# A change to a kernel

A Trainium2 kernel in raw Bass for eight cores. Each change is traced through the code before it is run; then its result is given, and at the end why.

## The inputs

From the reference program:

~~~python
kernel_name = 'mk_sandwich_d1_jaxref_1024_6fd208'
def setup_inputs(seed: int = 0):
    np.random.seed(seed)
    _w = jnp.asarray
    def _L0_attn_setup():
        import jax, jax.numpy as jnp
        import numpy as np
        _DENSE_LOCAL_W = 32
        _DYADIC = [48, 64, 96, 128, 192, 256, 384, 512, 768, 1024, 1536]
        OFFSETS = sorted(set(range(_DENSE_LOCAL_W + 1)) | set(_DYADIC))
        B, N, D, H = (2, 4096, 1024, 16)
        HD = D // H
        NEG = -1e+30
        def _shift(t, o):
            if o == 0:
                return t
            n = t.shape[2]
            return jnp.pad(t, ((0, 0), (0, 0), (o, 0), (0, 0)))[:, :, :n]
        key = jax.random.key(seed)
        ks = jax.random.split(key, 9)
        alphas = jnp.linspace(0.2, 2.0, H)
        delta = jnp.log1p(jnp.asarray(OFFSETS, dtype=jnp.float32))
        pos_bias = -delta[:, None] * alphas[None, :]
        return {'x': jax.random.normal(ks[0], (B, N, D), jnp.float32), 'qkv_w': jax.random.normal(ks[1], (3 * D, D), jnp.float32) * 0.02, 'qkv_b': jax.random.normal(ks[2], (3 * D,), jnp.float32) * 0.01, 'out_w': jax.random.normal(ks[3], (D, D), jnp.float32) * 0.02, 'out_b': jnp.zeros((D,), jnp.float32), 'gate_w': jax.random.normal(ks[4], (D, D), jnp.float32) * 0.02, 'gate_b': jnp.zeros((D,), jnp.float32), 'pos_bias': pos_bias, 'scale_embed': jax.random.normal(ks[5], (len(OFFSETS), HD), jnp.float32) * 0.02, 'if_gain': 1.0 + jax.random.normal(ks[6], (H,), jnp.float32) * 0.05}
    _L0_attn_in = _L0_attn_setup()
    def _L0_ffn_setup():
        import jax, jax.numpy as jnp
        import numpy as np
        OUT_FEATURES = 512
        IN_FEATURES = 512
        def _unfold_tt(G1, G2):
            W = jnp.einsum('abcd,cefg->abefdg', G1, G2)
            return W.reshape(OUT_FEATURES, IN_FEATURES)
        key = jax.random.key(seed)
        ks = jax.random.split(key, 5)
        std = np.sqrt(2.0 / IN_FEATURES).astype(np.float32)
        x = jax.random.normal(ks[0], (8, 4096, 2 * IN_FEATURES), dtype=jnp.float32)
        G1_R = jax.random.uniform(ks[1], (1, 32, 4, 32), jnp.float32, -std, std)
        G2_R = jax.random.uniform(ks[2], (4, 16, 1, 16), jnp.float32, -std, std)
        G1_I = jax.random.uniform(ks[3], (1, 32, 4, 32), jnp.float32, -std, std)
        G2_I = jax.random.uniform(ks[4], (4, 16, 1, 16), jnp.float32, -std, std)
        bias_real = jnp.zeros((OUT_FEATURES,), jnp.float32)
        bias_imag = jnp.zeros((OUT_FEATURES,), jnp.float32)
        return {'x': x, 'G1_R': G1_R, 'G2_R': G2_R, 'G1_I': G1_I, 'G2_I': G2_I, 'bias_real': bias_real, 'bias_imag': bias_imag}
    _L0_ffn_in = _L0_ffn_setup()
    _d = {
        "L0_attn_x": _L0_attn_in["x"],
        "L0_attn_qkv_w": _L0_attn_in["qkv_w"],
        "L0_attn_qkv_b": _L0_attn_in["qkv_b"],
        "L0_attn_out_w": _L0_attn_in["out_w"],
        "L0_attn_out_b": _L0_attn_in["out_b"],
        "L0_attn_gate_w": _L0_attn_in["gate_w"],
        "L0_attn_gate_b": _L0_attn_in["gate_b"],
        "L0_attn_pos_bias": _L0_attn_in["pos_bias"],
        "L0_attn_scale_embed": _L0_attn_in["scale_embed"],
        "L0_attn_if_gain": _L0_attn_in["if_gain"],
        "L0_ffn_G1_R": _L0_ffn_in["G1_R"],
        "L0_ffn_G2_R": _L0_ffn_in["G2_R"],
        "L0_ffn_G1_I": _L0_ffn_in["G1_I"],
        "L0_ffn_G2_I": _L0_ffn_in["G2_I"],
        "L0_ffn_bias_real": _L0_ffn_in["bias_real"],
        "L0_ffn_bias_imag": _L0_ffn_in["bias_imag"],
    }
    _x0 = _d["L0_attn_x"]
    _d["L0_attn_x"] = jax.random.normal(jax.random.fold_in(jax.random.key(seed), 1), (2, 8192, 1024), dtype=_x0.dtype)
    del _x0
    return _d
~~~

## The kernel

This version passes the check below.

~~~python
import contextlib
from collections import defaultdict
import numpy as np
import concourse.bass as bass
import concourse.mybir as mybir
from concourse.bass_utils import run_bass_kernel_spmd
F32 = mybir.dt.float32
F16 = mybir.dt.float16
AF = mybir.ActivationFunctionType
ALU = mybir.AluOpType
AX = mybir.AxisListType
B, N, D, H, HD = 2, 8192, 1024, 16, 64
TOK, HALO, TOT = 2048, 1536, 3584
NG = TOT // 512
NQ = TOK // 128
NU = 16
DENSE = list(range(33))
DYAD = [48, 64, 96, 128, 192, 256, 384, 512, 768, 1024, 1536]
OIDX = {o: i for i, o in enumerate(DENSE + DYAD)}
SLOT_OFF = [32 - s for s in range(33)] + [48] + \
           [256, 192, 128, 64] + [1536, 1024, 512] + [384, 96] + [768]
NS = len(SLOT_OFF)
CGROUPS = [(34, 4, 40, 2), (38, 3, 0, 16), (41, 2, 36, 9), (43, 1, 24, 1)]
LRUN, CRUN = 49, 47
WK = 112
ROW = H * WK
SKEW = ROW + 16
PIMG = 128 * 29696
NEG = -30000.0
CC = 48 + 128 + NS
ENGINES = ("sync", "tensor", "vector", "scalar", "gpsimd")
class Queues:
    def __init__(self):
        self.q = {e: [] for e in ENGINES}
        self.count = defaultdict(int)
    def op(self, eng, fn, *waits, done=True):
        tok = None
        if done:
            self.count[eng] += 1
            tok = (eng, self.count[eng])
        self.q[eng].append((fn, waits, tok, 1))
        return tok
    def dma(self, eng, slot, out, in_, *waits):
        self.count[slot] += 16
        tok = (slot, self.count[slot])
        self.q[eng].append((lambda e: e.dma_start(out=out, in_=in_), waits, tok, 16))
        return tok
    def emit(self, nc, stack):
        sems = {s: stack.enter_context(nc.semaphore("s_" + s)) for s in self.count}
        with nc.Block() as block:
            for eng in ENGINES:
                def body(e, ops=self.q[eng]):
                    seen = {}
                    for fn, waits, tok, amount in ops:
                        for w in waits:
                            if w is not None and seen.get(w[0], 0) < w[1]:
                                e.wait_ge(sems[w[0]], w[1])
                                seen[w[0]] = w[1]
                        if fn is None:
                            continue
                        ins = fn(e)
                        if tok is not None:
                            ins.then_inc(sems[tok[0]], amount)
                on_engine(block, eng)(body)
def on_engine(block, eng):
    return {"sync": block.sync, "tensor": block.tensor, "vector": block.vector,
            "scalar": block.scalar, "gpsimd": block.gpsimd}[eng]
def sv(h, off, *dims, p0=0, np_=128):
    pitch = h.shape[1]
    return bass.AP(h, p0 * pitch + off, [[pitch, np_]] + [list(d) for d in dims])
def build_program():
    nc = bass.Bass("TRN2", target_bir_lowering=False)
    t = {}
    def din(name, shape, dtype=F32):
        t[name] = nc.dram_tensor(name, shape, dtype, kind="ExternalInput")
    def dint(name, shape, dtype=F16):
        t[name] = nc.dram_tensor(name, shape, dtype, kind="Internal")
    din("xs", [TOT, D])
    for w in ("wk", "wq", "wg"):
        din(w, [4, 128, 2048])
    din("wv", [2, 128, 4096])
    din("wo", [128, 8192])
    din("consts", [128, CC])
    din("ob2", [2, D]); din("fb2", [2, D])
    din("pbm", [NU, 128, H * NS], F16)
    din("g1", [2, 4, 128, 128]); din("g2", [2, 128, 64])
    t["out"] = nc.dram_tensor("out", [TOK, D], F32, kind="ExternalOutput")
    dint("vimg", [TOT * D])
    dint("simg", [NQ * 128 * SKEW + 1024])
    dint("cimg", [NU * 128 * ROW + 1024])
    dint("plimg", [PIMG])
    dint("pcimg", [PIMG])
    dint("wbimg", [128 * 8192])
    es = contextlib.ExitStack()
    qs_ = Queues()
    op, dma = qs_.op, qs_.dma
    def sb(name, cols, dtype=F16):
        return es.enter_context(nc.sbuf_tensor(name, [128, cols], dtype))
    rk = sb("rk", 8 * TOT)
    rq = sb("rq", 8 * TOK)
    ry = sb("ry", 5 * 4096)
    rw0, rw1, rw2 = sb("rw0", 8192), sb("rw1", 8192), sb("rw2", 8192)
    rx = sb("rx", 3 * 1024, F32)
    rt = sb("rt", 2 * 1024)
    rv = sb("rv", 2 * 1024)
    rs = sb("rs", 2 * ROW)
    idb = sb("idb", 128)
    seb = sb("seb", NS)
    sel = sb("sel", 128)
    cst = sb("cst", CC, F32)
    zt = sb("zt", 1024)
    stt_ = sb("stt", 96, F32)
    smx = sb("smx", 48, F32)
    ps = es.enter_context(nc.psum_tensor("ps", [128, 4096], F32))
    ph = ps.bitcast(F16)
    kbc, qbc, gbc, vbc, hifg = (cst[:, 8 * i:8 * i + 8] for i in range(5))
    epsc = stt_[:, 95:96]
    bank = [None] * 8
    cl = dma("scalar", "cl", cst[:], t["consts"].ap())
    z0 = op("gpsimd", lambda e: e.memset(zt[:], 0.0))
    eps = op("vector", lambda e: e.memset(epsc, 1e-5))
    op("scalar", lambda e: e.activation(stt_[:, 94:95], epsc, AF.Sqrt), eps)
    def constants():
        op("vector", lambda e: e.tensor_copy(idb[:], cst[:, 48:176]), cl)
        op("vector", lambda e: e.tensor_scalar(seb[:], cst[:, 176:176 + NS], 8.0, None, ALU.mult))
        op("vector", lambda e: e.tensor_scalar(qbc, qbc, 0.125, None, ALU.mult))
        op("vector", lambda e: e.tensor_scalar(gbc, gbc, 0.5, None, ALU.mult))
        return op("vector", lambda e: e.tensor_scalar(hifg, hifg, 0.5, None, ALU.mult))
    xtok, xfree = {}, {}
    XB = [rx[:, i * 1024:(i + 1) * 1024] for i in range(3)] + [rv.bitcast(F32)[:, 0:1024]]
    XB += [rw1.bitcast(F32)[:, i * 1024:(i + 1) * 1024] for i in range(4)]
    def xr(tt):
        return XB[tt] if tt < 8 else XB[tt % 4]
    def x_load(tt):
        if tt < NG * 4:
            i = tt if tt < 8 else tt % 4
            xtok[tt] = dma("sync", f"xa{i}", xr(tt),
                           bass.AP(t["xs"], tt * 128 * D, [[D, 128], [1, D]]), xfree.get(tt))
    wkt, wqt, gts = {}, {}, []
    for i in range(8):
        x_load(i)
    def w_load(dst, name, n, *waits):
        c = 8192 // n
        return {i: dma("gpsimd", f"{name}{i}", dst[:, i * c:(i + 1) * c], t[name].ap()[i], *waits) for i in range(n)}
    def w_part(dst, name, i, *waits):
        return dma("gpsimd", f"{name}{i}", dst[:, i * 2048:(i + 1) * 2048], t[name].ap()[i], *waits)
    rqf = rq.bitcast(F32)
    GOFF = [oc * 1024 + 256 for oc in (5, 4)]
    wkt[0] = w_part(rw0, "wk", 0, xtok[0])
    wkt[1] = w_part(rw0, "wk", 1, xtok[2])
    wkt[2] = w_part(rw0, "wk", 2)
    wkt[3] = w_part(rw0, "wk", 3)
    def g_load(ri, *waits):
        gts.append((dma("gpsimd", f"ga{ri}", sv(rqf, GOFF[ri], [128, 4], [1, 128]),
                        bass.AP(t["g1"], ri * 4 * 128 * 128, [[128, 128], [128 * 128, 4], [1, 128]]), *waits),
                    dma("gpsimd", f"gb{ri}", sv(rqf, GOFF[ri] + 512, [1, 64]), t["g2"].ap()[ri])))
    for ri in range(2):
        g_load(ri)
    zeros = []
    for name in ("plimg", "pcimg"):
        o = 0
        while o < PIMG:
            n = min(128 * 4096, PIMG - o) // 128
            zeros.append((name, o, n))
            o += 128 * n
    zl = [None]
    def zero_fill(tok):
        if zeros:
            name, o, n = zeros.pop(0)
            src = sv(zt, 0, [0, n // 1024], [1, 1024])
            zl[0] = dma("scalar", "zero", bass.AP(t[name], o, [[n, 128], [1, n]]), src, z0, tok)
    AOFF, TOFF = 7 * 1024 + 256, 6 * 1024 + 256
    acc, tmp = sv(rqf, AOFF, [1, 512]), sv(rqf, TOFF, [1, 512])
    accw, tmpw = sv(rqf, AOFF, [16, 32], [1, 16]), sv(rqf, TOFF, [16, 32], [1, 16])
    W16 = [sv(rq, 2 * o + 1024, [1, 512]) for o in (AOFF, TOFF)]
    wst = {"tok": None, "free": [None, None], "n": 0}
    def w_step(k):
        ri, ic = k // 4, k % 4
        go, tk = GOFF[ri], wst["tok"]
        for c in range(4):
            a = sv(rqf, go + ic * 128 + c * 32, [1, 32], [0, 16])
            b = sv(rqf, go + 512 + c * 16, [0, 32], [1, 16])
            dst = accw if c == 0 else tmpw
            tk = op("gpsimd", lambda e, o_=dst, a_=a, b_=b: e.tensor_tensor(o_, a_, b_, ALU.mult), *gts[ri], tk)
            if c:
                tk = op("gpsimd", lambda e: e.tensor_tensor(acc, acc, tmp, ALU.add), tk)
        outs = [(1.0, [(ic, 0), (4 + ic, 1)])] if ri == 0 else \
               [(1.0, [(ic, 1)]), (-1.0, [(4 + ic, 0)])]
        last = tk
        for sign, places in outs:
            i = wst["n"] % 2
            wst["n"] += 1
            tk = op("gpsimd", lambda e, g=sign, w=W16[i]: e.tensor_scalar(w, acc, g, 0.0, ALU.mult, ALU.add),
                    last, wst["free"][i])
            for icg, oh in places:
                wst["free"][i] = dma("gpsimd", f"wb{i}", bass.AP(
                    t["wbimg"], icg * 1024 + oh * 512, [[8192, 128], [1, 512]]), W16[i], tk)
        wst["tok"] = tk
    y1t_tok, y1t_free = {}, [None, None]
    y1tok = {}
    trfree = [None]
    ysl = [(rw2, 0), (rw2, 4096)] + [(ry, i * 4096) for i in range(5)]
    def stats(src0, src1, base, *waits):
        st = [stt_[:, base:base + 6], stt_[:, base + 6:base + 12]]
        op("vector", lambda e: e.bn_stats(st[0], src0), *waits, done=False)
        b1 = op("vector", lambda e: e.bn_stats(st[1], src1))
        a = op("vector", lambda e: e.bn_aggr(stt_[:, base + 12:base + 14], stt_[:, base:base + 12]), b1)
        return a
    def ln_1(tt):
        x = xr(tt)
        base = (tt % 2) * 16
        a = stats(x[:, 0:512], x[:, 512:1024], base, xtok[tt])
        return op("scalar", lambda e: e.activation(stt_[:, base + 14:base + 15], stt_[:, base + 13:base + 14],
                                                   AF.Sqrt, bias=epsc), a, y1t_tok.get(tt - 2))
    def ln_2(tt, sq):
        x = xr(tt)
        y = rt[:, (tt % 2) * 1024:(tt % 2 + 1) * 1024]
        base = (tt % 2) * 16
        rstd, nmr, mean = (stt_[:, base + k:base + k + 1] for k in (14, 15, 12))
        r = op("vector", lambda e: e.reciprocal(rstd, rstd), sq)
        m = op("vector", lambda e: e.tensor_scalar(nmr, mean, rstd, -1.0, ALU.mult, ALU.mult), r)
        n = op("scalar", lambda e: e.activation(y, x, AF.Identity, bias=nmr, scale=rstd), m, y1t_free[tt % 2])
        y1t_tok[tt] = n
        nxt = tt + 8 if tt < 4 else tt + 4
        if nxt >= 8 and not 4 <= tt < 8:
            xfree[nxt] = n
            x_load(nxt)
    def ln_3(tt):
        g = tt // 4
        y = rt[:, (tt % 2) * 1024:(tt % 2 + 1) * 1024]
        for c in range(8):
            tp = op("tensor", lambda e, c=c: e.transpose(ph[:, 3 * 1024 + c * 128:3 * 1024 + (c + 1) * 128],
                                                         y[:, c * 128:(c + 1) * 128], idb[:]),
                    y1t_tok[tt], trfree[0], cc, done=(c == 7))
        y1t_free[tt % 2] = tp
        yt, yo = ysl[g]
        dst = sv(yt, yo + (tt % 4) * 128, [512, 8], [1, 128])
        src = sv(ph, 3 * 1024, [128, 8], [1, 128])
        trfree[0] = op("vector", lambda e: e.tensor_copy(dst, src), tp)
        y1tok[tt] = trfree[0]
    pjn, pjbanks = [0], [3]
    kev, qev = {}, {}
    vst = [None, None]
    vtok = {}
    def pj_bank():
        b = pjn[0] % pjbanks[0]
        pjn[0] += 1
        return b
    def fm_chunk(w, wt, g, oc, evict):
        b = pj_bank()
        yt, yo = ysl[g]
        for ic in range(8):
            wof = (oc // 2) * 2048 + ic * 256 + (oc % 2) * 128
            mm = op("tensor", lambda e, ic=ic, wof=wof: e.matmul(
                ps[:, b * 512:(b + 1) * 512], w[:, wof:wof + 128],
                yt[:, yo + ic * 512:yo + (ic + 1) * 512], start=(ic == 0), stop=(ic == 7)),
                wt[oc // 2], bank[b], *(y1tok[4 * g + j] for j in range(4)), done=(ic == 7))
        bank[b] = evict(ps[:, b * 512:(b + 1) * 512], mm)
        return mm
    def k_chunk(g, oc):
        def ev(src, mm):
            kev[g, oc] = op("scalar", lambda e: e.activation(
                rk[:, oc * TOT + g * 512:oc * TOT + (g + 1) * 512], src, AF.Identity, bias=kbc[:, oc:oc + 1]), mm, cc)
            return kev[g, oc]
        return fm_chunk(rw0, wkt, g, oc, ev)
    def q_chunk(g, oc):
        def ev(src, mm):
            qev[g, oc] = op("scalar", lambda e: e.activation(
                rq[:, oc * TOK + (g - 3) * 512:oc * TOK + (g - 2) * 512], src, AF.Identity,
                bias=qbc[:, oc:oc + 1], scale=0.125), mm, cc, *((wst["tok"], *wst["free"]) if g >= 4 else ()))
            return qev[g, oc]
        return fm_chunk(rw1, wqt, g, oc, ev)
    def v_chunk(tt, half, eng):
        g, s = tt // 4, tt % 2
        b = pj_bank()
        src = ps[:, b * 512:(b + 1) * 512]
        for ic in range(8):
            yt, yo = ysl[g]
            yo += ic * 512 + (tt % 4) * 128
            mm = op("tensor", lambda e, ic=ic, yo=yo: e.matmul(
                src, yt[:, yo:yo + 128], rw0[:, half * 4096 + ic * 512:half * 4096 + (ic + 1) * 512],
                start=(ic == 0), stop=(ic == 7)), wvt[half], bank[b], y1tok[tt], done=(ic == 7))
        dst = rv[:, s * 1024 + half * 512:s * 1024 + (half + 1) * 512]
        if eng == "scalar":
            bank[b] = op("scalar", lambda e: e.copy(dst, src), mm, vst[s])
        else:
            bank[b] = op("vector", lambda e: e.tensor_copy(dst, src), mm, vst[s])
        vtok[tt, half] = bank[b]
        if half == 1:
            vst[s] = dma("scalar", f"v{s}", bass.AP(t["vimg"], tt * 128 * D, [[D, 128], [1, D]]),
                         rv[:, s * 1024:(s + 1) * 1024], vtok[tt, 0], vtok[tt, 1])
            vdone[tt] = vst[s]
        return mm
    vdone, wvt = {}, {}
    qkn, rsn = [0], [0]
    rsfree = [None, None]
    sdone, cdone = {}, {}
    rstok = {}
    def qk_pair():
        b = 4 + 2 * (qkn[0] % 2)
        qkn[0] += 1
        return b
    def evict(eng, dst, src, *waits):
        if eng == "scalar":
            return op("scalar", lambda e: e.copy(dst, src), *waits)
        return op(eng, lambda e: e.tensor_copy(dst, src), *waits)
    def s_chunk(b, slot, c8, eng, mm):
        dst = sv(rs, slot * ROW + c8 * 8, [16, WK], [2, 4], [1, 2])
        src = sv(ps, b * 512, [1, WK], [WK, 4], [512, 2])
        bank[b] = bank[b + 1] = evict(eng, dst, src, mm, rsfree[slot])
        return bank[b]
    def local_chunk(qt, c8, eng):
        slot = (rsn[0] // 2) % 2
        rsn[0] += 1
        b = qk_pair()
        g = 3 + qt // 4
        n0 = qt * 128
        for hpl in range(4):
            hp = 4 * c8 + hpl
            for hb in range(2):
                for r in range(2):
                    mm = op("tensor", lambda e, hp=hp, hpl=hpl, hb=hb, r=r: e.matmul(
                        ps[hb * 64:(hb + 1) * 64, (b + r) * 512 + hpl * WK:(b + r) * 512 + (hpl + 1) * WK],
                        rq[r * 64:(r + 1) * 64, hp * TOK + n0 + hb * 64:hp * TOK + n0 + hb * 64 + 64],
                        rk[r * 64:(r + 1) * 64, hp * TOT + HALO + n0 + hb * 64 - 48:
                           hp * TOT + HALO + n0 + hb * 64 + 64],
                        start=True, stop=True, tile_position=(r * 64, hb * 64)),
                        bank[b], bank[b + 1], kev[g, hp], qev[g, hp], done=(hpl == 3 and hb == 1 and r == 1))
        rstok[c8] = s_chunk(b, slot, c8, eng, mm)
        if c8 == 1:
            for hb in range(2):
                rsfree[slot] = dma("sync", f"s{slot}",
                                   bass.AP(t["simg"], (qt * 128 + hb * 64) * SKEW, [[ROW, 64], [1, ROW]]),
                                   rs[hb * 64:(hb + 1) * 64, slot * ROW:(slot + 1) * ROW], rstok[0], rstok[1])
            sdone[qt] = rsfree[slot]
    sq = {}
    for i in range(6):
        if i < 5:
            sq[i] = ln_1(i)
        if i == 1:
            cc = constants()
        if 1 <= i < 5:
            ln_2(i - 1, sq[i - 1])
        if i >= 2:
            ln_3(i - 2)
    work = []
    for g in range(NG):
        work += [(k_chunk, g, oc) for oc in range(8)]
        if g >= 3:
            work += [(q_chunk, g, oc) for oc in range(8)]
    qk = []
    for n, (chunk, g, oc) in enumerate(work):
        tt = 4 + n // 2
        if n % 2 == 0:
            if n and tt - 1 < NG * 4:
                ln_3(tt - 1)
            if tt < NG * 4:
                ln_2(tt, sq[tt])
        elif tt + 1 < NG * 4:
            sq[tt + 1] = ln_1(tt + 1)
        mm = chunk(g, oc)
        if n % 4 == 3:
            k = n // 4
            if k < 8:
                w_step(k)
            if 1 <= k < 5:
                wqt[k - 1] = w_part(rw1, "wq", k - 1, mm, y1t_tok[3 + k])
            if k >= 3:
                zero_fill(mm)
        if chunk is k_chunk:
            lastk = mm
        elif oc == 7:
            qk += [(qt, c8) for qt in range((g - 3) * 4, (g - 2) * 4) for c8 in range(2)]
        if n % 2 == 1 and qk:
            local_chunk(*qk.pop(0), "vector")
    lastq = mm
    assert not zeros
    vst[0] = vst[1] = y1t_tok[NG * 4 - 1]
    wvt.update(w_load(rw0, "wv", 2, lastk))
    wgt = {}
    LB = [rw1[:, i * 784:(i + 1) * 784] for i in range(2)]
    CB = [rw1[:, 1568 + i * 752:1568 + (i + 1) * 752] for i in range(2)]
    PM = [rw1[:, 3072 + i * 704:3072 + (i + 1) * 704] for i in range(2)]
    PP = [rw1[:, 4480 + i * 704:4480 + (i + 1) * 704] for i in range(2)]
    QS = [rw1[:, 5888 + i * 704:5888 + (i + 1) * 704] for i in range(3)] + \
         [rt[:, i * 704:(i + 1) * 704] for i in range(2)] + [rx.bitcast(F16)[:, 4864:4864 + 704]]
    TB = [rx[:, i * 704:(i + 1) * 704] for i in range(2)]
    TH = [rx[:, 2048 + i * 512:2048 + (i + 1) * 512] for i in range(2)]
    NQS = len(QS)
    qsfree = [lastq] * NQS
    qstok = {}
    s1done, pdone, scat = {}, {}, {}
    gath = {}
    def coarse_qk(u, c8):
        slot = (rsn[0] // 2) % 2
        rsn[0] += 1
        b = qk_pair()
        for hpl in range(4):
            hp = 4 * c8 + hpl
            for k in range(2):
                for r in range(2):
                    mm = op("tensor", lambda e, hp=hp, hpl=hpl, k=k, r=r: e.matmul(
                        ps[k * 64:(k + 1) * 64, (b + r) * 512 + hpl * WK:(b + r) * 512 + (hpl + 1) * WK],
                        sv(rq, hp * TOK + 2 * u + k, [32, 64], p0=r * 64, np_=64),
                        sv(rk, hp * TOT + 2 * u + k, [32, WK], p0=r * 64, np_=64),
                        start=True, stop=True, tile_position=(r * 64, k * 64)),
                        bank[b], bank[b + 1], kev[6, 7], qev[6, 7], done=(hpl == 3 and k == 1 and r == 1))
        rstok[c8] = s_chunk(b, slot, c8, "scalar", mm)
        if c8 == 1:
            rsfree[slot] = dma("scalar", f"s{slot}", bass.AP(t["cimg"], u * 128 * ROW, [[ROW, 128], [1, ROW]]),
                               rs[:, slot * ROW:(slot + 1) * ROW], rstok[0], rstok[1])
            cdone[u] = rsfree[slot]
        return mm
    def coarse_qs(u):
        b = qk_pair()
        for hp in range(8):
            for k in range(2):
                for r in range(2):
                    mm = op("tensor", lambda e, hp=hp, k=k, r=r: e.matmul(
                        ps[k * 64:(k + 1) * 64, (b + r) * 512 + hp * NS:(b + r) * 512 + (hp + 1) * NS],
                        sv(rq, hp * TOK + 2 * u + k, [32, 64], p0=r * 64, np_=64),
                        seb[r * 64:(r + 1) * 64, :], start=True, stop=True, tile_position=(r * 64, k * 64)),
                        bank[b], bank[b + 1], cc, done=(hp == 7 and k == 1 and r == 1))
        s = u % NQS
        dst = sv(QS[s].tensor, QS[s].offset, [NS, 2], [2 * NS, 8], [1, NS])
        src = sv(ps, b * 512, [512, 2], [NS, 8], [1, NS])
        bank[b] = bank[b + 1] = qstok[u] = evict("scalar", dst, src, mm, qsfree[s])
        return mm
    def gather(v):
        s = v % 2
        for k in range(2):
            gl = dma("gpsimd", f"gl{s}",
                     sv(rw1, s * 784, [1, 16 * LRUN], p0=k * 64, np_=64),
                     bass.AP(t["simg"], (2 * v + k) * SKEW, [[32 * SKEW, 64], [1, 16 * LRUN]]),
                     *(sdone[q] for q in range(NQ)), s1done.get(v - 2), lastq)
        for k in range(2):
            gc = dma("gpsimd", f"gc{s}",
                     sv(rw1, 1568 + s * 752, [1, 16 * CRUN], p0=k * 64, np_=64),
                     bass.AP(t["cimg"], (2 * v + k) * 64 * ROW, [[SKEW, 64], [1, 16 * CRUN]]),
                     cdone[v], s1done.get(v - 2))
        gp = dma("gpsimd", f"gp{s}", PM[s], t["pbm"].ap()[v], s1done.get(v - 2), lastq)
        gath[v] = (gl, gc, gp)
    mxd, Zd, rzd = (smx[:, 16 * i:16 * i + 16] for i in range(3))
    expt = {}
    def softmax_a(v):
        s = v % 2
        L, C, T, Q = LB[s], CB[s], TB[s], QS[v % NQS]
        T3 = T.rearrange("p (h s) -> p h s", h=16)
        gl, gc, gp = gath[v]
        def logits(slot0, n, src, first):
            o_ = sv(rx, T.offset + slot0, [NS, 16], [1, n])
            q_ = sv(Q.tensor, Q.offset + slot0, [NS, 16], [1, n])
            return op("vector", lambda e: e.scalar_tensor_tensor(o_, q_, 1.0, src, ALU.add, ALU.mult),
                      *first)
        w = (gl, gc, qstok[v], pdone.get(v - 2))
        logits(0, 33, sv(rw1, L.offset + 16 * 16, [1, 16], [16, 33]), w)
        logits(33, 1, sv(rw1, L.offset, [1, 16], [16, 1]), ())
        for s0, n, p0, st in CGROUPS:
            a = logits(s0, n, sv(rw1, C.offset + p0 * 16, [1, 16], [st * 16, n]), ())
        qsfree[v % NQS] = a
        s1done[v] = op("vector", lambda e: e.tensor_tensor(T, T, PM[s], ALU.add), a, gp)
        m = op("vector", lambda e: e.tensor_reduce(mxd, T3, AX.X, ALU.max), s1done[v])
        mb = sv(smx, 0, [1, 16], [0, NS])
        d = op("vector", lambda e: e.tensor_tensor(T3, T3, mb, ALU.subtract), m)
        expt[v] = op("scalar", lambda e: e.activation(T, T, AF.Exp), d)
    def softmax_b(v):
        P_, T = PP[v % 2], TB[v % 2]
        T3 = T.rearrange("p (h s) -> p h s", h=16)
        z = op("vector", lambda e: e.tensor_reduce(Zd, T3, AX.X, ALU.add), expt[v])
        rz = op("vector", lambda e: e.reciprocal(rzd, Zd), z)
        po = P_.rearrange("p (s h) -> p s h", h=16)
        ti = sv(rx, T.offset, [1, NS], [NS, 16])
        rb = sv(smx, 32, [0, NS], [1, 16])
        pdone[v] = op("vector", lambda e: e.tensor_tensor(po, ti, rb, ALU.mult), rz, scat.get(v - 2))
    def scatter(v):
        P_ = PP[v % 2]
        sem = f"sc{v % 2}"
        for k in range(2):
            c = 2 * v + k
            dma("sync", sem, bass.AP(t["plimg"], c * SKEW + 256, [[32 * SKEW, 64], [1, 528]]),
                P_[k * 64:(k + 1) * 64, 0:528], pdone[v], zl[0])
            dma("sync", sem, bass.AP(t["plimg"], c * SKEW, [[32 * SKEW, 64], [1, 16]]),
                P_[k * 64:(k + 1) * 64, 528:544])
        for s0, n, p0, st in CGROUPS:
            scat[v] = dma("sync", sem,
                          bass.AP(t["pcimg"], v * 128 * SKEW + p0 * 16, [[SKEW, 128], [st * 16, n], [1, 16]]),
                          P_[:, s0 * 16:(s0 + n) * 16].rearrange("p (s h) -> p s h", h=16))
    CF = 0
    PR = [16384 + i * ROW for i in range(2)]
    PH = 16384 + 2 * ROW
    VB = [16384 + 3 * ROW + i * 2048 for i in range(3)]
    PT = [rv, rs]
    prfree, vbfree, ptfree, phfree = [()] * 2, [None] * 3, [None] * 2, [None] * 2
    raw, vld, pcp, ptt = {}, {}, {}, {}
    def raw_load(U, *waits):
        s, kind, idx = U % 2, "cl"[U // NU], U % NU
        img = t["plimg"] if kind == "l" else t["pcimg"]
        for half in range(2):
            raw[U] = dma("sync", f"bp{s}", sv(rk, PR[s], [1, ROW], p0=half * 64, np_=64),
                         bass.AP(img, (idx * 128 + half * 64) * SKEW, [[ROW, 64], [1, ROW]]), *prfree[s], *waits)
    def v_load(U):
        s, kind, idx = U % 3, "cl"[U // NU], U % NU
        for half in range(2):
            if kind == "l":
                src = bass.AP(t["vimg"], (HALO + idx * 128 + half * 64 - 48) * D, [[D, WK], [1, D]])
            else:
                src = bass.AP(t["vimg"], (2 * idx + half) * D, [[32 * D, WK], [1, D]])
            vld[U] = dma("sync", f"bv{s}", sv(rk, VB[s] + half * 1024, [1, 1024], np_=WK), src, vbfree[s],
                         *(vdone[tt] for tt in range(NG * 4)))
    def p_sort(U, hh, eng):
        dst = sv(rk, PH + hh * 8 * WK, [WK, 8], [1, WK])
        src = sv(rk, PR[U % 2] + hh * 8, [1, 8], [16, WK])
        pcp[U, hh] = evict(eng, dst, src, raw[U], phfree[hh])
        if hh == 1:
            prfree[U % 2] = (pcp[U, 0], pcp[U, 1])
    def p_turn(U, hh, b, eng):
        for h in range(8):
            tp = op("tensor", lambda e, h=h: e.transpose(
                bass.AP(ph, b * 1024 + h * 128, [[8192, WK], [1, 128]]),
                sv(rk, PH + (hh * 8 + h) * WK, [1, WK]), idb[:]), pcp[U, hh], bank[b], done=(h == 7))
        phfree[hh] = tp
        bank[b] = ptt[U, hh] = evict(eng, PT[U % 2][0:WK, hh * 1024:(hh + 1) * 1024],
                                     bass.AP(ph, b * 1024, [[8192, WK], [1, 1024]]), tp, ptfree[U % 2])
    def pv_unit(U, b):
        s = U % 3
        if U >= NU:
            for q in range(2):
                op("tensor", lambda e, q=q: e.matmul(
                    sv(ps, (b + q) * 512, [128, 4], [1, 32], [32, 4]), idb[:],
                    sv(rk, CF + 4 * q * TOK + 4 * (U - NU), [TOK, 4], [64, 32], [1, 4]), start=True, stop=False),
                    cpart[NU - 1], bank[b], bank[b + 1], done=False)
        for half in range(2):
            for hp in range(8):
                for r in range(2):
                    h = 2 * hp + r
                    mm = op("tensor", lambda e, h=h, hp=hp, r=r, half=half: e.matmul(
                        ps[r * 64:(r + 1) * 64, b * 512 + hp * 128 + half * 64:b * 512 + hp * 128 + half * 64 + 64],
                        sv(rk, VB[s] + half * 1024 + h * 64, [1, 64], np_=WK),
                        PT[U % 2][0:WK, h * 128 + half * 64:h * 128 + half * 64 + 64],
                        start=(U < NU), stop=(U < NU or (half == 1 and hp % 4 == 3)), tile_position=(0, r * 64)),
                        ptt[U, 0], ptt[U, 1], vld[U], bank[b], bank[b + 1], done=(hp == 7 and r == 1))
        vbfree[s] = ptfree[U % 2] = mm
        return mm
    def class_turn(U):
        b = qk_pair()
        p_turn(U, 0, b, "scalar")
        p_turn(U, 1, b + 1, "scalar")
    def class_sort(U):
        p_sort(U, 0, "vector")
        p_sort(U, 1, "vector")
    cpart = {}
    def class_pv(u):
        b = qk_pair()
        mm = pv_unit(u, b)
        src = sv(ps, b * 512, [128, 8], [1, 128])
        dst = sv(rk, CF + u * 128, [TOK, 8], [1, 128])
        bv = sv(cst, 24, [1, 8], [0, 128])
        cpart[u] = bank[b] = bank[b + 1] = op(
            "vector", lambda e: e.tensor_tensor(dst, src, bv, ALU.add), mm, lastqk)
    gslot = {3: 0, 4: 1, 5: 2, 6: 3}
    gtok, thfree, gn = {}, [None, None], [0]
    def g_chunk(g, oc):
        s = gn[0] % 2
        gn[0] += 1
        def ev(src, mm):
            th = op("scalar", lambda e: e.activation(TH[s], src, AF.Tanh, bias=gbc[:, oc:oc + 1], scale=0.5),
                    mm, thfree[s])
            dst = ry[:, gslot[g] * 4096 + oc * 512:gslot[g] * 4096 + (oc + 1) * 512]
            gtok[g, oc] = thfree[s] = op("gpsimd", lambda e: e.tensor_scalar(
                dst, TH[s], hifg[:, oc:oc + 1], hifg[:, oc:oc + 1], ALU.mult, ALU.add), th, gfree[g])
            return th
        return fm_chunk(rw2, wgt, g, oc, ev)
    XS = [rqf[:, 4096 + i * 1024:4096 + (i + 1) * 1024] for i in range(4)]
    obr, fbr = rt[:, 0:1024], rt[:, 1024:2048]
    brt = []
    def bias_rows():
        hi = rs[0:2, 2048:3072]
        z = op("gpsimd", lambda e: e.memset(rt[:], 0.0), rsfree[0], rsfree[1], qsfree[3], qsfree[4])
        a = op("gpsimd", lambda e: e.memset(sel[:], 0.0))
        a = op("gpsimd", lambda e: e.memset(sel[0:2, :], 1.0), a)
        for i, (nm, dst) in enumerate((("ob2", obr), ("fb2", fbr))):
            b = XS[i][0:2, :]
            ld = dma("gpsimd", f"br{i}", b, t[nm].ap(), lastqk)
            a = op("gpsimd", lambda e, b=b: e.tensor_copy(hi, b), ld, a)
            a = op("gpsimd", lambda e, b=b, d_=dst[0:2, :]: e.tensor_tensor(d_, b, hi, ALU.subtract), a, z)
            a = op("gpsimd", lambda e, d_=dst[0:1, :]: e.tensor_copy(d_, hi[0:1, :]), a)
        brt.append(a)
    gfree = {}
    lastqk = None
    wbl = wol = None
    gwork = [(g, oc) for g in range(3, NG) for oc in range(8)]
    def g_next(n):
        for _ in range(n):
            if gwork:
                g, oc = gwork.pop(0)
                mm = g_chunk(g, oc)
                if oc == 7:
                    gfree[g + 1] = mm
    wbig, wo_ = rw0, rq
    vwork = [(tt, half) for tt in range(NG * 4) for half in range(2)]
    bank_v, y01free = [None], []
    def v_next(n):
        for _ in range(n):
            if vwork:
                tt, half = vwork.pop(0)
                mm = v_chunk(tt, half, "scalar")
                if (tt, half) == (7, 1):
                    y01free.append(mm)
                if (tt, half) == (11, 1):
                    gfree[3] = mm
                bank_v[0] = mm
    while qk:
        local_chunk(*qk.pop(0), "vector")
        v_next(1)
    NB = 35
    for s in range(NB):
        if s < 16:
            coarse_qk(s, 0)
            v_next(1)
            coarse_qk(s, 1)
            v_next(1)
        if s < 16:
            if s >= 2:
                softmax_a(s - 2)
            lastqk = coarse_qs(s)
            if s >= 2:
                v_next(1)
            if s in (4, 6, 8, 10):
                wgt[s // 2 - 2] = w_part(rw2, "wg", s // 2 - 2, *y01free)
        elif s < 19:
            if s == 16:
                v_next(len(vwork))
                prfree[0] = prfree[1] = (lastqk,)
                vbfree[0] = vbfree[1] = vbfree[2] = lastqk
                phfree[0] = phfree[1] = lastqk
                thfree[0] = thfree[1] = qsfree[5]
                ptfree[0], ptfree[1] = vst[0], rsfree[0]
                for u in range(2):
                    raw_load(u, scat[u])
                for u in range(3):
                    v_load(u)
            g_next(2)
            if s < 18:
                softmax_a(s - 2)
            softmax_b(s - 3)
            scatter(s - 3)
            g_next(2 if s < 18 else 1)
            for i in range((s - 16) * 3, min((s - 15) * 3, 8)):
                wol = dma("gpsimd", "wol", wo_[:, i * 1024:(i + 1) * 1024],
                          bass.AP(t["wo"], i * 1024, [[8192, 128], [1, 1024]]), lastqk)
        else:
            w = s - 19
            if w == 0:
                op("scalar", None, vst[0], vst[1], rsfree[0], rsfree[1], done=False)
                op("vector", None, vst[0], vst[1], rsfree[0], rsfree[1], done=False)
                class_sort(0)
                raw_load(2, scat[2])
                class_turn(0)
                class_sort(1)
            U = w + 3
            raw_load(U, *((scat[U],) if U < NU else (scat[v] for v in range(NU))))
            if w < 13:
                g_next(1)
            class_turn(w + 1)
            class_sort(w + 2)
            class_pv(w)
            v_load(U)
            if w in (12, 13):
                wbl = dma("gpsimd", "wbl", wbig[:, (w - 12) * 4096:(w - 11) * 4096],
                          bass.AP(t["wbimg"], (w - 12) * 4096, [[8192, 128], [1, 4096]]),
                          bank_v[0], wst["free"][0], wst["free"][1])
        if s + 1 - 2 in range(NU):
            gather(s - 1)
        if s < 16 and s - 3 in range(NU):
            softmax_b(s - 3)
            scatter(s - 3)
        if s == 24:
            bias_rows()
    smlast = pdone[NU - 1]
    FO = [rx[:, i * 1024:(i + 1) * 1024] for i in range(2)]
    GA = [rw1[:, (2 + i) * 1024:(3 + i) * 1024] for i in range(2)]
    X2 = [rw1[:, (4 + i) * 1024:(5 + i) * 1024] for i in range(2)]
    XT = [rw1[:, (6 + i) * 1024:(7 + i) * 1024] for i in range(2)]
    xsl, xsfree = {}, [brt[0]] * 4
    odone = []
    pvm, gat, opm, x1t, c1t, x2t, x2f, ffm, aggt, xtt = ({} for _ in range(10))
    def sc(i, n=1):
        return stt_[:, i:i + n]
    def x_again(tt):
        if tt < NQ:
            xsl[tt] = dma("sync", f"xs{tt % 4}", XS[tt % 4],
                          bass.AP(t["xs"], (HALO + tt * 128) * D, [[D, 128], [1, D]]), xsfree[tt % 4])
    opb, ffb = {}, {}
    pjn[0], pjbanks[0] = 0, 4
    def d_pv(tt):
        pvm[tt] = pv_unit(NU + tt, 5)
    def d_gate(tt):
        g = 3 + tt // 4
        src = sv(ps, 5 * 512, [128, 8], [1, 128])
        gsrc = sv(ry, gslot[g] * 4096 + (tt % 4) * 128, [512, 8], [1, 128])
        go = GA[tt % 2].rearrange("p (a n) -> p a n", a=8)
        bank[5] = bank[6] = gat[tt] = op("vector", lambda e: e.tensor_tensor(go, src, gsrc, ALU.mult),
                                         pvm[tt], gtok[g, 7], opm.get(tt - 2), smlast)
    def proj(src, w, wrow, half, *waits):
        b = pj_bank()
        dst = ps[:, b * 512:(b + 1) * 512]
        op("tensor", lambda e: e.matmul(dst, sel[:], wrow[:, half * 512:(half + 1) * 512], start=True, stop=False),
           bank[b], brt[0], *waits, done=False)
        for ic in range(8):
            mm = op("tensor", lambda e, ic=ic: e.matmul(
                dst, src[:, ic * 128:(ic + 1) * 128], w[:, ic * 1024 + half * 512:ic * 1024 + (half + 1) * 512],
                start=False, stop=(ic == 7)), done=(ic == 7))
        return b, mm
    def d_op(tt, half):
        opb[tt, half], opm[tt] = proj(GA[tt % 2], wo_, obr, half, gat[tt], wol)
    def d_ln(tt):
        X = XS[tt % 4]
        src = [ps[:, opb[tt, h] * 512:(opb[tt, h] + 1) * 512] for h in range(2)]
        Xh = [X[:, h * 512:(h + 1) * 512] for h in range(2)]
        a = stats(src[0], src[1], 0, opm[tt])
        q = op("scalar", lambda e: e.activation(sc(14), sc(13), AF.Sqrt, bias=epsc), a)
        r = op("vector", lambda e: e.reciprocal(sc(14), sc(14)), q)
        c1 = sc(80 + tt % 4)
        for h in range(2):
            x1t[tt] = bank[opb[tt, h]] = op("vector", lambda e, h=h: e.scalar_tensor_tensor(
                Xh[h], src[h], sc(14), Xh[h], ALU.mult, ALU.add), r, xsl[tt])
        op("vector", lambda e: e.tensor_tensor(c1, sc(12), sc(14), ALU.mult), done=False)
        a = stats(Xh[0], Xh[1], 16, x1t[tt])
        q = op("scalar", lambda e: e.activation(sc(30), sc(29), AF.Sqrt, bias=epsc), a)
        r = op("vector", lambda e: e.reciprocal(sc(30), sc(30)), q)
        m = op("vector", lambda e: e.tensor_scalar(sc(31), sc(28), sc(30), -1.0, ALU.mult, ALU.mult), r)
        x2t[tt] = op("scalar", lambda e: e.activation(X2[tt % 2], X, AF.Identity, bias=sc(31), scale=sc(30)),
                     m, x2f.get(tt - 2))
    def d_tr(tt):
        for c in range(8):
            tp = op("tensor", lambda e, c=c: e.transpose(ph[:, 7 * 1024 + c * 128:7 * 1024 + (c + 1) * 128],
                                                         X2[tt % 2][:, c * 128:(c + 1) * 128], idb[:]),
                    x2t[tt], bank[7], done=(c == 7))
        x2f[tt] = tp
        bank[7] = xtt[tt] = op("scalar", lambda e: e.copy(XT[tt % 2], ph[:, 7168:8192]), tp, ffm.get(tt - 2))
    def d_ffn(tt):
        for half in range(2):
            ffb[tt, half], ffm[tt] = proj(XT[tt % 2], wbig, fbr, half, xtt[tt], wbl)
    def ff_src(tt):
        return [ps[:, ffb[tt, h] * 512:(ffb[tt, h] + 1) * 512] for h in range(2)]
    def d_fin1(tt):
        src = ff_src(tt)
        a = stats(src[0], src[1], 32, ffm[tt])
        aggt[tt] = op("scalar", lambda e: e.activation(sc(46), sc(45), AF.Sqrt, bias=epsc), a)
    def d_fin2(tt):
        r = op("vector", lambda e: e.reciprocal(sc(46), sc(46)), aggt[tt])
        m = op("vector", lambda e: e.scalar_tensor_tensor(
            sc(47), sc(44), sc(46), sc(80 + tt % 4), ALU.mult, ALU.add), r)
        m = op("vector", lambda e: e.tensor_scalar(sc(47), sc(47), -1.0, None, ALU.mult), m)
        fom[tt] = m
    def d_fo(tt):
        src, m = ff_src(tt), fom[tt]
        for h in range(2):
            fo = FO[tt % 2][:, h * 512:(h + 1) * 512]
            fot[tt] = bank[ffb[tt, h]] = op(
                "scalar", lambda e, fo=fo, h=h: e.activation(fo, src[h], AF.Identity, bias=sc(47), scale=sc(46)),
                m, fofree[tt % 2])
    fofree, fot, fom = [pdone[NU - 1]] * 2, {}, {}
    def d_out(tt):
        X = XS[tt % 4]
        a = op("gpsimd" if tt < NQ - 2 else "vector",
               lambda e: e.tensor_tensor(X, X, FO[tt % 2], ALU.add), fot[tt], x2t[tt])
        fofree[tt % 2] = a
        xsfree[tt % 4] = dma("sync", f"o{tt % 4}", bass.AP(t["out"], tt * 128 * D, [[D, 128], [1, D]]), X, a)
        odone.append(xsfree[tt % 4])
    bank[3] = trfree[0]
    for tt in range(4):
        x_again(tt)
    for s in range(NQ + 4):
        old, tr, pj = (s - 3 if 0 <= s - 3 < NQ else None, s - 2 if 0 <= s - 2 < NQ else None,
                       s - 1 if 0 <= s - 1 < NQ else None)
        if s + 3 < NQ:
            raw_load(NU + s + 3)
        if s + 1 < NQ:
            p_turn(NU + s + 1, 0, 4, "scalar")
        if s + 2 < NQ:
            p_sort(NU + s + 2, 0, "gpsimd")
        if old is not None:
            d_fin1(old)
        if s < NQ:
            d_pv(s)
            if s + 3 < NQ:
                v_load(NU + s + 3)
        if old is not None:
            d_fin2(old)
        if s < NQ:
            d_gate(s)
        if pj is not None:
            d_op(pj, 0)
        if tr is not None:
            d_tr(tr)
        if s + 1 < NQ:
            p_turn(NU + s + 1, 1, 4, "scalar")
        if s + 2 < NQ:
            p_sort(NU + s + 2, 1, "gpsimd")
        if old is not None:
            d_fo(old)
        if pj is not None:
            d_op(pj, 1)
        if pj is not None:
            d_ln(pj)
        g_next(3)
        if tr is not None:
            d_ffn(tr)
        if old is not None:
            d_out(old)
        if s >= 3:
            x_again(s + 1)
    op("sync", None, *odone[-4:], done=False)
    with nc.allow_non_contiguous_dma(reason="skewed rows"):
        qs_.emit(nc, es)
    es.close()
    return nc
def _g1(g1):
    g1 = np.asarray(g1, np.float32).reshape(32, 4, 32)
    p = np.arange(128)
    out = np.empty((4, 128, 4, 32), np.float32)
    for c in range(4):
        for ic in range(4):
            out[ic, :, c, :] = g1[:, c, ic * 8 + p // 16].T
    return out.reshape(4, 128, 128)
def _g2(g2):
    g2 = np.asarray(g2, np.float32).reshape(4, 16, 16)
    p = np.arange(128)
    out = np.empty((128, 4, 16), np.float32)
    for c in range(4):
        out[:, c, :] = g2[c, :, p % 16]
    return out.reshape(128, 64)
def _wchunks(wT, n):
    w = wT.reshape(8, 128, n, 1024 // n)
    return np.ascontiguousarray(w.transpose(2, 1, 0, 3).reshape(n, 128, 8192 // n))
def _cols(v):
    return np.ascontiguousarray(np.asarray(v, np.float32).reshape(8, 128).T)
def _build_inputs(ins):
    x = np.asarray(ins["L0_attn_x"], np.float32)
    qkv = np.asarray(ins["L0_attn_qkv_w"], np.float32)
    qkvb = np.asarray(ins["L0_attn_qkv_b"], np.float32)
    se = np.asarray(ins["L0_attn_scale_embed"], np.float32)
    pb = np.asarray(ins["L0_attn_pos_bias"], np.float32)
    sidx = [OIDX[o] for o in SLOT_OFF]
    seT = np.ascontiguousarray(se[sidx].T)
    fb = np.concatenate([np.asarray(ins["L0_ffn_bias_real"], np.float32),
                         np.asarray(ins["L0_ffn_bias_imag"], np.float32)])
    ob = np.asarray(ins["L0_attn_out_b"], np.float32)
    woT = np.asarray(ins["L0_attn_out_w"], np.float32).T
    consts = np.zeros((128, CC), np.float32)
    for i, v in enumerate((qkvb[1024:2048], qkvb[0:1024], ins["L0_attn_gate_b"], qkvb[2048:3072],
                           np.repeat(np.asarray(ins["L0_attn_if_gain"], np.float32), HD))):
        consts[:, 8 * i:8 * i + 8] = _cols(v)
    consts[0, 41] = 1.0
    consts[:, 48:176] = np.eye(128, dtype=np.float32)
    consts[:, 176:] = np.concatenate([seT, seT], axis=0)
    common = dict(
        wq=_wchunks(qkv[0:1024].T, 4), wk=_wchunks(qkv[1024:2048].T, 4),
        wv=_wchunks(qkv[2048:3072].T, 2), wg=_wchunks(np.asarray(ins["L0_attn_gate_w"], np.float32).T, 4),
        wo=np.ascontiguousarray(woT.reshape(8, 128, 1024).transpose(1, 0, 2).reshape(128, 8192)),
        ob2=np.stack([ob, ob]), fb2=np.stack([fb, fb]), consts=consts,
        g1=np.stack([_g1(ins["L0_ffn_G1_R"]), _g1(ins["L0_ffn_G1_I"])]),
        g2=np.stack([_g2(ins["L0_ffn_G2_R"]), _g2(ins["L0_ffn_G2_I"])]),
    )
    tok = (32 * np.arange(64)[None, None, :] + 2 * np.arange(NU)[:, None, None]
           + np.arange(2)[None, :, None]).reshape(NU, 128)
    in_maps = []
    for core in range(8):
        b, qq = core // 4, core % 4
        s0 = qq * TOK
        xs = np.zeros((TOT, D), np.float32)
        src = x[b, max(s0 - HALO, 0): s0 + TOK]
        xs[TOT - src.shape[0]:] = src
        pbm = np.empty((NU, 128, H, NS), np.float32)
        for s, o in enumerate(SLOT_OFF):
            ok = (s0 + tok) >= o
            pbm[:, :, :, s] = np.where(ok[:, :, None], pb[OIDX[o]][None, None, :], NEG)
        in_maps.append(dict(common, xs=xs, pbm=pbm.reshape(NU, 128, H * NS).astype(np.float16)))
    return in_maps
_prog_cache = {}
def kernel(**inputs):
    in_maps = _build_inputs(inputs)
    if "nc" not in _prog_cache:
        _prog_cache["nc"] = build_program()
    nc = _prog_cache["nc"]
    res = run_bass_kernel_spmd(nc, in_maps, core_ids=list(range(8)))
    out = np.empty((B, N, D), np.float32)
    for core in range(8):
        b, qq = core // 4, core % 4
        out[b, qq * TOK:(qq + 1) * TOK] = res.results[core]["out"]
    return out
~~~

## The check

Each version is built for the chip and then run in the instruction-level simulator with its race detector on. The run must end, and the outputs must be finite and agree with the reference within bounds. A version can fail by a data race, a semaphore race, a deadlock, NaN or inf, wrong values, a read of memory that it has not written, or a refusal by the build. The simulator fills memory that was never written with NaN and refuses most reads of bytes that still belong to an earlier tile.

## Change 1, to the kernel above

~~~diff
--- before.py
+++ after.py
@@ -200,10 +200,10 @@
     y1tok = {}
     trfree = [None]
     ysl = [(rw2, 0), (rw2, 4096)] + [(ry, i * 4096) for i in range(5)]
-    def stats(src0, src1, base, *waits):
+    def stats(src0, src1, base, *waits, second=None):
         st = [stt_[:, base:base + 6], stt_[:, base + 6:base + 12]]
         op("vector", lambda e: e.bn_stats(st[0], src0), *waits, done=False)
-        b1 = op("vector", lambda e: e.bn_stats(st[1], src1))
+        b1 = op("vector", lambda e: e.bn_stats(st[1], src1), second)
         a = op("vector", lambda e: e.bn_aggr(stt_[:, base + 12:base + 14], stt_[:, base:base + 12]), b1)
         return a
     def ln_1(tt):
@@ -690,7 +690,7 @@
         if tt < NQ:
             xsl[tt] = dma("sync", f"xs{tt % 4}", XS[tt % 4],
                           bass.AP(t["xs"], (HALO + tt * 128) * D, [[D, 128], [1, D]]), xsfree[tt % 4])
-    opb, ffb = {}, {}
+    opb, ffb, oph = {}, {}, {}
     pjn[0], pjbanks[0] = 0, 4
     def d_pv(tt):
         pvm[tt] = pv_unit(NU + tt, 5)
@@ -701,7 +701,7 @@
         go = GA[tt % 2].rearrange("p (a n) -> p a n", a=8)
         bank[5] = bank[6] = gat[tt] = op("vector", lambda e: e.tensor_tensor(go, src, gsrc, ALU.mult),
                                          pvm[tt], gtok[g, 7], opm.get(tt - 2), smlast)
-    def proj(src, w, wrow, half, *waits):
+    def proj(src, w, wrow, half, *waits, late=None):
         b = pj_bank()
         dst = ps[:, b * 512:(b + 1) * 512]
         op("tensor", lambda e: e.matmul(dst, sel[:], wrow[:, half * 512:(half + 1) * 512], start=True, stop=False),
@@ -709,15 +709,16 @@
         for ic in range(8):
             mm = op("tensor", lambda e, ic=ic: e.matmul(
                 dst, src[:, ic * 128:(ic + 1) * 128], w[:, ic * 1024 + half * 512:ic * 1024 + (half + 1) * 512],
-                start=False, stop=(ic == 7)), done=(ic == 7))
+                start=False, stop=(ic == 7)), late if ic == 4 else None, done=(ic == 7))
         return b, mm
     def d_op(tt, half):
         opb[tt, half], opm[tt] = proj(GA[tt % 2], wo_, obr, half, gat[tt], wol)
+        oph[tt, half] = opm[tt]
     def d_ln(tt):
         X = XS[tt % 4]
         src = [ps[:, opb[tt, h] * 512:(opb[tt, h] + 1) * 512] for h in range(2)]
         Xh = [X[:, h * 512:(h + 1) * 512] for h in range(2)]
-        a = stats(src[0], src[1], 0, opm[tt])
+        a = stats(src[0], src[1], 0, oph[tt, 0], second=oph[tt, 1])
         q = op("scalar", lambda e: e.activation(sc(14), sc(13), AF.Sqrt, bias=epsc), a)
         r = op("vector", lambda e: e.reciprocal(sc(14), sc(14)), q)
         c1 = sc(80 + tt % 4)
@@ -732,15 +733,20 @@
         x2t[tt] = op("scalar", lambda e: e.activation(X2[tt % 2], X, AF.Identity, bias=sc(31), scale=sc(30)),
                      m, x2f.get(tt - 2))
     def d_tr(tt):
-        for c in range(8):
-            tp = op("tensor", lambda e, c=c: e.transpose(ph[:, 7 * 1024 + c * 128:7 * 1024 + (c + 1) * 128],
-                                                         X2[tt % 2][:, c * 128:(c + 1) * 128], idb[:]),
-                    x2t[tt], bank[7], done=(c == 7))
+        for q in range(2):
+            for c in range(4 * q, 4 * q + 4):
+                tp = op("tensor", lambda e, c=c: e.transpose(ph[:, 7 * 1024 + c * 128:7 * 1024 + (c + 1) * 128],
+                                                             X2[tt % 2][:, c * 128:(c + 1) * 128], idb[:]),
+                        x2t[tt], bank[7], done=(c == 7))
         x2f[tt] = tp
-        bank[7] = xtt[tt] = op("scalar", lambda e: e.copy(XT[tt % 2], ph[:, 7168:8192]), tp, ffm.get(tt - 2))
+        for q in range(2):
+            xtt[tt, q] = op("scalar", lambda e, q=q: e.copy(
+                XT[tt % 2][:, q * 512:(q + 1) * 512], ph[:, 7168 + q * 512:7168 + (q + 1) * 512]),
+                tp, brt[0], ffm.get(tt - 2))
+        bank[7] = xtt[tt, 1]
     def d_ffn(tt):
         for half in range(2):
-            ffb[tt, half], ffm[tt] = proj(XT[tt % 2], wbig, fbr, half, xtt[tt], wbl)
+            ffb[tt, half], ffm[tt] = proj(XT[tt % 2], wbig, fbr, half, xtt[tt, 0], wbl, late=xtt[tt, 1])
     def ff_src(tt):
         return [ps[:, ffb[tt, h] * 512:(ffb[tt, h] + 1) * 512] for h in range(2)]
     def d_fin1(tt):
@@ -790,18 +796,17 @@
             d_fin2(old)
         if s < NQ:
             d_gate(s)
+        if old is not None:
+            d_fo(old)
         if pj is not None:
             d_op(pj, 0)
+            d_op(pj, 1)
         if tr is not None:
             d_tr(tr)
         if s + 1 < NQ:
             p_turn(NU + s + 1, 1, 4, "scalar")
         if s + 2 < NQ:
             p_sort(NU + s + 2, 1, "gpsimd")
-        if old is not None:
-            d_fo(old)
-        if pj is not None:
-            d_op(pj, 1)
         if pj is not None:
             d_ln(pj)
         g_next(3)
~~~

### Trace

1. Hunks in order.
- `stats` gains `second=None`, handed as a wait to the second `bn_stats`.
- A dict `oph` appears beside `opb`, `ffb`.
- `proj` gains `late=None`, a wait on the `ic == 4` matmul only.
- `d_op` stores `oph[tt, half]`; `d_ln` gates its first `bn_stats` on half 0 and its second on half 1.
- `d_tr` nests its transposes in two loops and splits the ScalarE copy of bank 7 into two copies of 512 columns, with `brt[0]` as a further wait; keys become `xtt[tt, q]`.
- `d_ffn` waits `xtt[tt, 0]` first and `xtt[tt, 1]` late.
- In the last loop `d_fo(old)` moves before `d_op(pj, 0)`, and `d_op(pj, 1)` moves directly after `d_op(pj, 0)`.

2. Does `second` reach every caller safely? `ln_1` and `d_fin1` pass positional waits only, so `second` is None there, and `emit` skips it by `if w is not None`. In `d_ln` the call is `stats(src[0], src[1], 0, oph[tt, 0], second=oph[tt, 1])`. Each token is the `mm` of `ic == 7`, the one with `done=True`, so both are real tokens. The lookup is made in `d_ln(pj)`, which follows both `d_op` calls in the same trip.

3. Can the first `bn_stats` now meet a PE write? It reads bank `opb[tt,0]` while half 1 is being accumulated into `opb[tt,1]`. `pj_bank` gives successive values modulo 4, so the banks differ. The Trainium skill's PSUM page puts the collision at the same bank and quadrant; different banks run clean. The bias-row matmul and `ic` 0..7 of half 0 all precede the `oph[tt,0]` increment on TensorE, whose matmuls complete in program order. No collision here.

4. Does losing the early `opm[tt]` wait uncover a later access? The second `bn_stats` waits for half 1; `bn_aggr` waits `b1`; Sqrt waits `a`; the reciprocal waits that; both `scalar_tensor_tensor` reads wait `r`. So `src[1]` is still read only after half 1 has finished. The first `bn_stats` writes `stt_[:, 0:6]`, whose previous reader, the previous trip's `bn_aggr`, was waited for through `a`, `q`, `r`. Its own result is covered as before: VectorE is strict FIFO and `b1` comes after it. The new wait between the two weakens nothing.

5. `proj`'s late wait: is operand order legal and is the data covered? In `op("tensor", lambda e, ic=ic: e.matmul(...), late if ic == 4 else None, done=...)` the comma ends the lambda, so the conditional lands in `*waits`. For `d_ffn`, `ic` 0..3 read `XT[:, 0:512]`, guarded by `xtt[tt, 0]` on the preceding `sel` matmul; `ic` 4..7 read columns 512..1023, guarded by `xtt[tt, 1]`. The tokens match the halves exactly. A wait inside an accumulation group changes no flags: `start` belongs to the `sel` matmul, and no other matmul enters between. `d_op` leaves `late` None and gates all on `gat[tt]`.

6. `d_tr` by hand: q=0 gives c=0..3 with `done` False, so `tp` is None for the moment; q=1 gives c=4..7, and c=7 is `done`. `x2f[tt] = tp` is read after both, so it is the real token. Both copies wait that `tp`, so neither reads bank 7 while TensorE writes it. Copy q takes `ph[:, 7168+512q : 7168+512q+512]`, F16, all inside bank 7 (7168..8191), into `XT` columns 512q..; `q=q` is bound, and together they cover the 1024 columns. `bank[7] = xtt[tt, 1]` is the later of two FIFO ScalarE copies, so the next `d_tr` waits for both.

7. XT reuse: the copies wait `ffm.get(tt - 2)`, which is half 1's last matmul, later than half 0's. At tt=0 and 1 it is None; `XT` then lies over the old `QS` slots in `rw1`. The last VectorE reads of `QS` precede the `m` op that `x2t` waits on, and `tp` waits `x2t`, so that chain orders them. `brt[0]` was appended in `bias_rows()` at s == 24 of the 35-trip loop, before `d_tr` is ever called, so indexing succeeds and the wait is only extra.

8. Moved `d_fo(old)`: its inputs are `fom[old]`, set by `d_fin2` a few lines above, and `ffb`, set in the previous trip. `fom` and `fot` are bound before the loop. Does it collide over `sc(46)`, `sc(47)`? The next `d_fin2` writes `sc(47)` only after `r`, which waits `aggt`, a ScalarE op queued after this `d_fo`. FO slots wait `fofree[tt % 2]`, the add of tile tt-2. `d_out` still waits `fot`, `x2t`. Each of these waits is explicit or follows ScalarE order.

9. Bank rotation. s=0: gates take 0,1,2. s=1: op(0) takes 3,0, gates 1,2,3; bank 3's holder is op(0), and `d_ln(0)` set `bank[3]` before `g_next`. s=2: op(1) takes 0,1; the two remaining gates take 2,3 (32 in total, 11+13 done earlier, 8 left); ffn(0) takes 0,1 after `d_ln(1)`. s=3: `d_fo(0)` sets banks 0,1; op(2) takes 2,3; ffn(1) takes 0,1. A middle trip, s=8, repeats 2,3 then 0,1. In every case the freeing token is assigned before the reuse. The allocation sequence is unchanged, since `d_op(pj, 1)` moved past no other `pj_bank` call.

10. Tail trips: s=16 has old=13, tr=14, pj=15; s=17 has old=14, tr=15 and no pj; s=18 has old=15. Guards `if old`, `if pj`, `if tr` match. `d_fo` never runs before its own `d_ffn`.

11. Deadlock? Every new wait, `oph`, `xtt[tt, q]`, `brt[0]`, names an op emitted earlier in program order, and each queue keeps that order, so no cycle can form. For instance ScalarE's `d_fo` now stands before the `d_tr` copy; its chain is `d_fin2`, then `aggt`, then `ffm` of the prior trip, none behind the copy. VectorE's `d_gate` behind `d_fin2` does not feed `d_fo`.

12. Values: the same arithmetic on the same data, only split. No new memory or dtype form: a ScalarE copy from PSUM F16 to SBUF F16 existed in full width. Consumers of the old `xtt[tt]` key: only `d_ffn`, which was renamed.

13. Weighing: no fault followed from any step. The riskiest new access is the first `bn_stats` reading one projection bank while TensorE fills the other, closed by `oph[tt, 0]` with the distinct banks of `pj_bank`; next is the split `XT`, closed by `late=xtt[tt, 1]`. The forecast is that the version passes.

Verdict before the run: it passes the check (chance of passing: 93 in 100).

### Result

The version passed the check. It also gave the right result on a Trainium2 chip.

## Why change 1 passed

A near version failed with a data race:

~~~text
PsumBankConflict: PSUM bank conflict (core 0): Activation READ(ps) and the earlier PE WRITE(ps) both use PSUM bank 7, partitions 0-31, and nothing orders them: the earlier instruction is PE instruction #4122 and engine Activation is only synchronized with PE instructions through #4118.
Prior Instruction I-5083 :  PE Matmult out=[dt.float16@ps_set+8064:[[8192, 128], [1, 128]]] in=[dt.float16@idb_set:[[128, 128], [1, 128]], dt.float16@rw1_set+4992:[[8192, 128], [1, 128]]] start_tensor_calc=True stop_tensor_calc=True is_transpose=True tile_size=(128, 128) tile_position=(0, 0)  update:S[s_tensor]++1
[cut]
~~~

From that version to this one:

~~~diff
--- before.py
+++ after.py
@@ -691,5 +691,5 @@
             xsl[tt] = dma("sync", f"xs{tt % 4}", XS[tt % 4],
                           bass.AP(t["xs"], (HALO + tt * 128) * D, [[D, 128], [1, D]]), xsfree[tt % 4])
-    opb, ffb, oph, trq = {}, {}, {}, {}
+    opb, ffb, oph = {}, {}, {}
     pjn[0], pjbanks[0] = 0, 4
     def d_pv(tt):
@@ -738,11 +738,10 @@
                 tp = op("tensor", lambda e, c=c: e.transpose(ph[:, 7 * 1024 + c * 128:7 * 1024 + (c + 1) * 128],
                                                              X2[tt % 2][:, c * 128:(c + 1) * 128], idb[:]),
-                        x2t[tt], bank[7], done=(c % 4 == 3))
-            trq[tt, q] = tp
+                        x2t[tt], bank[7], done=(c == 7))
         x2f[tt] = tp
         for q in range(2):
             xtt[tt, q] = op("scalar", lambda e, q=q: e.copy(
                 XT[tt % 2][:, q * 512:(q + 1) * 512], ph[:, 7168 + q * 512:7168 + (q + 1) * 512]),
-                trq[tt, q], brt[0], ffm.get(tt - 2))
+                tp, brt[0], ffm.get(tt - 2))
         bank[7] = xtt[tt, 1]
     def d_ffn(tt):
~~~

The easiest place to break is `d_tr`, where the copy out of PSUM bank 7 is now two copies. Each reads only 512 of the 1024 columns, so letting the first start after four transposes looks harmless. The printed version keeps `done=(c == 7)` and has both copies wait on `tp`, the last transpose, so ScalarE touches bank 7 only after TensorE has finished with it.

The near version used `done=(c % 4 == 3)` and `trq[tt, q]`. Its message names a PE write at `ps_set+8064`, which is 7168 + 7·128, so c=7. Its source, `rw1_set+4992`, is 4096 + 896, in `X2[0]`. Activation was synchronized only through #4118, four before #4122, hence c=3. The reader is therefore most likely the q=0 copy, though the message does not print its columns. That copy's bytes are disjoint from c=7's.

The deciding rule is in the message and in the Trainium skill's PSUM page: two engines may not use one bank and quadrant at once, whatever the addresses.

The early `bn_stats` in `d_ln` is safe by the same rule, because `pj_bank` puts the two halves in different banks. `late=xtt[tt, 1]` covers the second half of `XT`.

The trace in hindsight. The forecast was right. Step 6 decided it: q=0 leaves `tp` None, c=7 supplies the token, and both copies wait on it, so neither reads bank 7 during a TensorE write. Step 3 closed the other early read by distinct banks. Recounted: gates 11 + 13 of 32 leave 8, and the rotation of step 9 holds; the tail tiles of step 10 hold. None rests on left-out lines. The run bears out the waits in steps 5 and 8; the near version's run confirms that the wait singled out in step 6 is essential. Step 13 ranks the `bn_stats` read as riskiest, whereas the near failure lay in the bank 7 copy.

To carry over. When a PSUM evacuation is split so that part of it can start earlier, check that the reader is ordered with every TensorE write to the same bank and quadrant, not only with those to the columns it reads; an early read is safe where the remaining writes go to another bank.
